# A change to a kernel

A Trainium2 kernel in raw Bass. Each change is traced through the code before it is run; then its result is given, and at the end why.

## The inputs

From the reference program:

~~~python
kernel_name = 'mk_seq_preln_d2_jaxref_r8_9f8cfd'
~~~

The reference program's inputs, by name, type and shape:

~~~text
L0_attn_x: float32 [4, 512, 256]
L0_attn_q_kernel: float32 [16, 256, 128]
L0_attn_kv_kernel: float32 [2, 8, 256, 128]
L0_attn_out_kernel: float32 [16, 128, 256]
L0_attn_q_norm_scale: float32 [128]
L0_attn_k_norm_scale: float32 [128]
L0_ffn_gate_w: float32 [16, 256]
L0_ffn_w1: float32 [16, 352, 256]
L0_ffn_w2: float32 [16, 256, 176]
L0_ffn_shared_w1: float32 [704, 256]
L0_ffn_shared_w2: float32 [256, 352]
L1_attn_Wq: float32 [256, 256]
L1_attn_Wk: float32 [256, 256]
L1_attn_Wv: float32 [256, 256]
L1_attn_Wo: float32 [256, 256]
L1_attn_bo: float32 [256]
L1_ffn_w1: float32 [1024, 256]
L1_ffn_b1: float32 [1024]
L1_ffn_w2: float32 [256, 1024]
L1_ffn_b2: float32 [256]
~~~

## The kernel

This version passes the check below. Parts that the changes do not touch are left out, as marked.

~~~python
from contextlib import ExitStack
import concourse.bass as bass
from concourse import mybir
F32 = mybir.dt.float32
F32R = mybir.dt.float32r
BF16 = mybir.dt.bfloat16
ALU = mybir.AluOpType
ACT = mybir.ActivationFunctionType
AX = mybir.AxisListType
I32 = mybir.dt.int32
P = 128
BATCHES, SEQ, D = 4, 512, 256
TT = SEQ // P
KT = D // P
NTILES = BATCHES * TT
LN_EPS = 1e-5
HEADS0, KV0, HD0 = 16, 8, 128
RMS_EPS = 1e-6
ATTN_SCALE0 = 0.08838834764831845
GROUPS = KV0
STEPS = GROUPS * TT
OLDER_STEPS = STEPS - GROUPS
K_RING, V_RING, PROB_RING, PART_RING = 2 * GROUPS, 4 * GROUPS, 4, 4
LAST_LAG = 10
FILL_STEPS = 2 * GROUPS
CHUNKS, STAGES = GROUPS + 4, 3
EXPERTS, INTER, TOP_K, SHARED = 16, 176, 6, 352
FEATS = EXPERTS * INTER + SHARED
FT = -(-FEATS // P)
ROUTE, ROUTED = 18, 17
SHARED_TILES = SHARED // P
WEIGHTED = FT - SHARED_TILES
C_RING = 3
SG_RING = 3
PIECE = 32
HEADS1, HD1 = 16, 16
PAIRS = HEADS1 // 2
HEADS_T = P // HD1
PAIRS_T = HEADS_T // 2
VW = 32
MAX_ROW = 48
STACK_RING = 4
COPIES = ((0, 0, 1), (0, 1, 0))
STACK_ROWS, HEAD_ROWS = 3 * HD1, 64
STACKED = 2 * 16
KEPT_COPIES = 2 * 3 * 16
S1_RING = 3
SCALE1 = 0.25
RAW_USES, FIRST_USES, LAST_USES = 8, 4, 6
DFF = 1024
HT = DFF // P
H_RING = 3
QUANT_EPS = 1e-8
WABS_PARTS, TERN_PARTS, SIGN_PARTS = 4, 4, 2
def build(nc, dram, out):
    with ExitStack() as ctx:
        def sem(name):
            return ctx.enter_context(nc.semaphore(name))
        def sb(name, shape, dt=F32, where=None):
            return (where or ctx).enter_context(nc.sbuf_tensor(name, shape, dt))
        ps = ctx.enter_context(nc.psum_tensor("ps", [P, 8, 512], F32))
# ... lines 62 to 89 left out
        nmax = sb("nmax", [P, 2, 2], where=part_a)
        psums = sb("psums", [P, 2, 2], where=part_a)
        rsums = sb("rsums", [P, 2, 2], where=part_a)
        prob = yT[:].rearrange("p a (b h f) -> p (a b) h f", b=2, h=2)
        probT = sb("probT", [P, 2, 2, P], where=part_a)
        parted = sb("parted", [P, PART_RING, 2, 2, P], where=part_a)
        enc = [sb(f"enc_{part}", [P, 2, 2 * P], F32R, part_a) for part in ("hi", "lo")]
        rope1 = sb("rope1", [P, 2, 3 * P], where=part_a)
        rope2 = sb("rope2", [P, 2, 3 * P], where=part_a)
        qkn = sb("qkn", [P, 2, 3 * P], where=part_a)
        cos_in, sin_in = (yT[:, i, :].rearrange("p (t f) -> p t f", t=TT) for i in range(2))
        sq = rope2
        stage = x_res[:, TT:NTILES, :].rearrange("p (s a) d -> p s (a d)", s=STAGES)
        part_a.close()
        part_b = ExitStack()
        w1moe = [sb(f"w1moe_{part}", [P, FT, KT, 2, P], F32R, part_b) for part in ("hi", "lo")]
        w2moe = [sb(f"w2moe_{part}", [P, FT, D], F32R, part_b) for part in ("hi", "lo")]
        gate = sb("gate", [P, KT, 2, EXPERTS], F32R, part_b)
        w2_in = sb("w2_in", [P, 2, D], where=part_b)
        w1_in = yT[:].rearrange("p s (c h f) -> p s c h f", c=KT, h=2)
        c_rows = sb("c_rows", [P, C_RING, SEQ], where=part_b)
        sb("gap_b0", [P, 64], where=part_b)
        lg = sb("lg", [P, TT, EXPERTS], where=part_b)
        gmax = sb("gmax", [P, TT], where=part_b)
        gate_in = lg[:, 0:KT, :]
        gsum = sb("gsum", [P, TT], where=part_b)
        ginv = sb("ginv", [P, TT], where=part_b)
        gprob = sb("gprob", [P, TT, EXPERTS + 2], where=part_b)
        gtop = sb("gtop", [P, TT, 8], where=part_b)
        gmark = sb("gmark", [P, TT, EXPERTS + 2], where=part_b)
        gexp = gmark[:, :, 0:EXPERTS]
        gmask = lg
        comb = sb("comb", [P, TT, PIECE], where=part_b)
        cT = xn[0:PIECE, 0:2, :].rearrange("p a d -> p (a d)")
        sb("gap_b1", [P, 256], where=part_b)
        sg = sb("sg", [P, SG_RING, SEQ], where=part_b)
        moe_act = [sb(f"moe_act_{part}", [P, 2, SEQ], F32R, part_b) for part in ("hi", "lo")]
        part_b.close()
        part_c = ExitStack()
        wqk1 = [sb(f"wqk1_{part}", [P, KT, 2 * D], F32R, part_c) for part in ("hi", "lo")]
        wqk1_in = sb("wqk1_in", [P, KT * 2 * D], where=part_c)
        wv1 = [sb(f"wv1_{part}", [P, KT, D], F32R, part_c) for part in ("hi", "lo")]
        wv1_in = sb("wv1_in", [P, KT * D], where=part_c)
        wo1 = sb("wo1", [P, KT, D], where=part_c)
        bo1 = sb("bo1", [P, D], where=part_c)
        b1m = sb("b1m", [P, HT], where=part_c)
        wabs = sb("wabs", [P, 2 * WABS_PARTS], where=part_c)
        wsum = sb("wsum", [P, 2], where=part_c)
        wscl = sb("wscl", [P, 2], where=part_c)
        whalf = sb("whalf", [P, 2], where=part_c)
        wmhalf = sb("wmhalf", [P, 2], where=part_c)
        xnT1 = [sb(f"xnT1_{part}", [P, KT, SEQ], F32R, part_c) for part in ("hi", "lo")]
        wm1 = sb("wm1", [P, KT, DFF], where=part_c)
        wm2 = sb("wm2", [P, HT, D], where=part_c)
        oT1 = sb("oT1", [P, 2, SEQ], where=part_c)
        oinv = sb("oinv", [P, 2, TT, 4], where=part_c)
        ones = sb("ones", [P, P], where=part_c)
        sb("gap_c1", [P, 48], where=part_c)
        qk1 = [sb(f"qk1_{part}", [P, 2, 2, SEQ], F32R, part_c) for part in ("hi", "lo")]
        qst = sb("qst", [P, STACK_RING, SEQ], F32R, part_c)
        kst = sb("kst", [P, STACK_RING, SEQ], F32R, part_c)
        v1 = sb("v1", [P, TT, HEADS1 * VW], where=part_c)
        nm1 = sb("nm1", [P, 2, TT, P], where=part_c)
        qsm = sb("qsm", [P, 2, SEQ], F32R, part_c)
        raw = sb("raw", [P, 2, SEQ], where=part_c)
        otok = sb("otok", [P, TT, D], where=part_c)
        oTn = sb("oTn", [P, KT, SEQ], where=part_c)
        pT1 = sb("pT1", [P, 2, 4, TT, SEQ], where=part_c)
        b2r = sb("b2r", [P, D], where=part_c)
        part_c.close()
        part_d = ExitStack()
        wneg = sb("wneg", [P, 2, KT * DFF], where=part_d)
        part_d.close()
        hact = sb("hact", [P, H_RING, SEQ], where=part_d)
        hact2 = [sb(f"hact_{part}", [P, H_RING, SEQ], F32R, part_d) for part in ("hi", "lo")]
        sb("gap_d", [P, 8192], where=part_d)
        wt1 = sb("wt1", [P, KT, DFF], F32R, part_d)
        wt2 = sb("wt2", [P, HT, D], F32R, part_d)
        part_d.close()
        x_loaded = [sem(f"x_loaded{i}") for i in range(3)]
        consts_loaded = sem("consts_loaded")
        tables_loaded = sem("tables_loaded")
        chunk_loaded = [sem(f"chunk_loaded{i}") for i in range(STAGES)]
        gate_loaded = sem("gate_loaded")
        comb_kept = sem("comb_kept")
        c_loaded = [sem(f"c_loaded{i}") for i in range(C_RING)]
        moe_loaded = [sem(f"moe_loaded{i}") for i in range(2)]
        moe_high, moe_split = sem("moe_high"), sem("moe_split")
        gate_high, gate_split = sem("gate_high"), sem("gate_split")
# ... lines 179 to 193 left out
        projected, squared, v0_kept = sem("projected"), sem("squared"), sem("v0_kept")
# ... lines 195 to 200 left out
        prob_turned, probT_ready, probT_parted = sem("prob_turned"), sem("probT_ready"), sem("probT_parted")
        attended, enc_high, enc_split = sem("attended"), sem("enc_high"), sem("enc_split")
        heads_used, out0_added = sem("heads_used"), sem("out0_added")
# ... lines 204 to 215 left out
        bias_added, bias2_added = sem("bias_added"), sem("bias2_added")
# ... lines 217 to 226 left out
        block = ctx.enter_context(nc.Block())
        def wait(eng, s, value):
            if not (isinstance(value, int) and value <= 0):
                eng.wait_ge(s, value)
        def alone(m):
            return m % STEPS < GROUPS
        def with_older(m):
            return m // STEPS * OLDER_STEPS + max(m % STEPS - GROUPS + 1, 0)
# ... lines 235 to 237 left out
        def slot_age(j):
            age = 1
            while sg_slot(j - age) != sg_slot(j):
                age += 1
            return age
        def owners(m):
            owner = [EXPERTS if f < SHARED else min((f - SHARED) // INTER, EXPERTS - 1) for f in range(m * P, m * P + P)]
            starts = [f for f in range(P) if f == 0 or owner[f] != owner[f - 1]]
            return [(owner[f], f, end) for f, end in zip(starts, starts[1:] + [P])]
        c_slot = lambda m: (m - SHARED_TILES) % C_RING
        def c_count(m):
            return 16 * sum(len(owners(i)) for i in range(SHARED_TILES, m + 1) if c_slot(i) == c_slot(m))
        C_COUNTS = [max(c_count(m) for m in range(SHARED_TILES, FT) if c_slot(m) == s) for s in range(C_RING)]
        def c_last(b, m):
            before = [i for i in range(SHARED_TILES, FT) if c_slot(i) == c_slot(m)]
            at = before.index(m)
            return b * WEIGHTED + before[at - 1] - SHARED_TILES + 1 if at else (b - 1) * WEIGHTED + before[-1] - SHARED_TILES + 1
        def s1_slot(p):
            return 1 if p % (2 * TT * PAIRS) == 2 * TT * PAIRS - 1 else p % (2 * TT * PAIRS) % S1_RING
        def s1_age(p):
            age = 1
            while s1_slot(p - age) != s1_slot(p):
                age += 1
            return age
        def raw_before(b):
            if isinstance(b, int) and b in (0, BATCHES):
                return -2 if b == 0 else FIRST_USES + RAW_USES * (BATCHES - 2) + LAST_USES
            return b * RAW_USES - (RAW_USES - FIRST_USES)
        MLP_LATER = {(2, 1): 3, (2, 4): 4, (2, 6): 5, (3, 0): 6, (3, 2): 7, (3, 7): 8}
        MLP_AFTER = {(0, 3): 0, (0, 7): 1, (1, 6): 2, **MLP_LATER}
        GELU_AFTER = {(1, 4): 0, (1, 5): 1, (1, 7): 2, **MLP_LATER}
        TAIL1 = 4
        SCALES_AT = (4, 5)
        SUM_AT = {(n, i): 2 * n + i // 4 for n in range(4) for i in (2, 6)}
        TERN_AT = {(5 + q // 3, 1 + 2 * (q % 3)): q for q in range(2 * TERN_PARTS)}
# ... lines 273 to 276 left out
        def _(sp):
            sp.dma_start(ident[:], dram["c_ident"]).then_inc(consts_loaded, 16)
            sp.dma_start(x_res[:, 0, :], dram["x"][0, 0:P]).then_inc(x_loaded[0], 16)
            def load_chunk(j):
                if j >= STAGES + GROUPS:
                    sp.wait_ge(wo_split, j - STAGES - GROUPS + 1)
                elif j >= STAGES:
                    sp.wait_ge(wqkv_split, j - STAGES + 1)
                src = dram["wqkv"][:, j] if j < GROUPS else dram["wo0"][:, 4 * (j - GROUPS):4 * (j - GROUPS) + 4, :]
                sp.dma_start(stage[:, j % STAGES, :], src.rearrange("p c f -> p (c f)")).then_inc(chunk_loaded[j % STAGES], 16)
            load_chunk(0)
            load_chunk(1)
            sp.dma_start(qks[:, 0:2, :], dram["qs"].unsqueeze(0).unsqueeze(0).to_broadcast((P, 2, P))
                         ).then_inc(tables_loaded, 16)
            sp.dma_start(qks[:, 2, :], dram["ks"].unsqueeze(0).to_broadcast((P, P))).then_inc(tables_loaded, 16)
            sp.dma_start(cos_in, dram["c_cos"]).then_inc(tables_loaded, 16)
            sp.dma_start(sin_in, dram["c_sin"]).then_inc(tables_loaded, 16)
            sp.dma_start(older[:], dram["c_older"]).then_inc(older_loaded, 16)
            for j in range(2, STAGES):
                load_chunk(j)
            sp.dma_start(x_res[:, 1:TT, :], dram["x"][0, P:SEQ].rearrange("(t p) d -> p t d", p=P)).then_inc(x_loaded[1], 16)
            for j in range(STAGES, CHUNKS):
                load_chunk(j)
            sp.wait_ge(wo_split, CHUNKS - GROUPS)
            sp.dma_start(x_res[:, TT:NTILES, :], dram["x"][1:BATCHES].rearrange("b (t p) d -> p (b t) d", p=P)
                         ).then_inc(x_loaded[2], 16)
            for which in range(2):
                sp.dma_start(copies[:, which, :, STACK_ROWS:HEAD_ROWS, :],
                             dram["c_rows"][which].unsqueeze(0).unsqueeze(0).to_broadcast(
                                 (2, HEADS_T, HEAD_ROWS - STACK_ROWS, SEQ))).then_inc(rows_kept, 16)
            wait(sp, out0_added, BATCHES * TT)
            sp.dma_start(gate_in, dram["gate"]).then_inc(gate_loaded, 16)
            def keep_comb(b):
                sp.wait_ge(route_step, b * ROUTE + (3 + ROUTE))
                sp.dma_start(comb_rows[b], cT[0:EXPERTS + 1, :]).then_inc(comb_kept, 16)
                sp.wait_ge(comb_kept, 16 * (b + 1))
            def spread_rows(b, m):
                if b >= 1 or m >= SHARED_TILES + C_RING:
                    sp.wait_ge(weighted, c_last(b, m))
                for row, first, end in owners(m):
                    sp.dma_start(c_rows[first:end, c_slot(m), :],
                                 comb_rows[b, row].unsqueeze(0).to_broadcast((end - first, SEQ))
                                 ).then_inc(c_loaded[c_slot(m)], 16)
            def keep_copies(b, tile):
                if b >= 1:
                    for s in range(STACK_RING):
                        sp.wait_ge(stacked[s], STACKED * (2 * (b - 1) + tile + 1))
                for which in range(2):
                    if b == 0:
                        sp.wait_ge(qk1_split, 2 * tile + which + 1)
                    else:
                        sp.wait_ge(raw_used, (raw_before(b) if tile else raw_before(b - 1) + 4) + which + 1)
                    for copy, part in enumerate(COPIES[which]):
                        sp.dma_start(copies[tile, which, :, copy * HD1:(copy + 1) * HD1, :],
                                     qk1[part][:, tile, which, :].bitcast(F32)).then_inc(copies_kept[tile], 16)
            def stack_pair(b, n):
                k = b * PAIRS + n
                if n % PAIRS_T == 0:
                    sp.wait_ge(copies_kept[n // PAIRS_T], KEPT_COPIES * (b + 1))
                if k >= STACK_RING:
                    sp.wait_ge(st_ready, (k - STACK_RING + 1) * 2 * TT)
                for which, dst in enumerate((qst, kst)):
                    h = n % PAIRS_T * 2
                    sp.dma_start(dst[:, n % STACK_RING, :].bitcast(F32),
                                 copies[n // PAIRS_T, which, h:h + 2].rearrange("h r f -> (h r) f")
                                 ).then_inc(stacked[n % STACK_RING], 16)
            for j in range(FT + 4):
                if j < FT:
                    if j >= 2:
                        sp.wait_ge(moe_split, j - 1)
                    sp.dma_start(w1_in[:, j % 2], dram["w1moe"][:, j]).then_inc(moe_loaded[j % 2], 16)
                    sp.dma_start(w2_in[:, j % 2, :], dram["w2moe"][:, j]).then_inc(moe_loaded[j % 2], 16)
                if j == SHARED_TILES + 4:
                    keep_comb(0)
                if j >= SHARED_TILES + 4:
                    spread_rows(0, j - 4)
            for b in range(1, BATCHES):
                keep_comb(b)
                for m in range(SHARED_TILES, FT):
                    if b == BATCHES - 1 and m == 12:
                        sp.wait_ge(gu_ready, b * FT + 11)
                        sp.dma_start(wqk1_in[:], dram["wqk1"]).then_inc(wqk1_loaded, 16)
                        sp.dma_start(wv1_in[:], dram["wv1"]).then_inc(wv1_loaded, 16)
                        sp.dma_start(wo1[:], dram["wo1"]).then_inc(c_rest_loaded, 16)
                        sp.dma_start(bo1[:], dram["bo1"].unsqueeze(0).to_broadcast((P, D))).then_inc(c_rest_loaded, 16)
                    spread_rows(b, m)
                    if b == BATCHES - 1:
                        if m == 21:
                            sp.wait_ge(rows_kept, 2 * 16)
                            keep_copies(0, 0)
                        if m == 22:
                            stack_pair(0, 0)
                            stack_pair(0, 1)
                        if m == 23:
                            keep_copies(0, 1)
            for b in range(BATCHES):
                if b >= 1:
                    keep_copies(b, 0)
                for n in range(2 if b == 0 else 0, PAIRS):
                    if b >= 1 and n == PAIRS_T:
                        keep_copies(b, 1)
                    stack_pair(b, n)
            sp.dma_start(b2r[:], dram["b2"].unsqueeze(0).to_broadcast((P, D))).then_inc(b2_loaded, 16)
            for b in range(BATCHES):
                for half in range(2):
                    t = 2 * half
                    sp.wait_ge(y_added, (BATCHES + b) * TT + t + 2)
                    sp.dma_start(out[b, t * P:(t + 2) * P].rearrange("(t p) d -> p t d", p=P),
                                 x_res[:, b * TT + t:b * TT + t + 2, :]).then_inc(out_stored, 16)
            sp.wait_ge(out_stored, 16 * 2 * BATCHES)
        @block.gpsimd
        def _(pool):
            nc.gpsimd.memset(minus_half[:], -0.5).then_inc(half_set, 1)
            nc.gpsimd.memset(eps_sum[:], HD0 * RMS_EPS).then_inc(half_set, 1)
            pool.dma_start(ident_b[:], dram["c_ident"]).then_inc(masks_loaded, 16)
            pool.dma_start(causal[:], dram["c_causal"]).then_inc(masks_loaded, 16)
            pool.wait_ge(half_set, 2)
            def rstd(i):
                pool.wait_ge(ln_var, i + 1)
                nc.gpsimd.tensor_tensor(ln_rs[:], ln_ve[:], minus_half[:, 0:TT], ALU.pow).then_inc(ln_rstd, 1)
            def tile_rms(b, t):
                pool.wait_ge(tile_var, b * TT + t + 1)
                nc.gpsimd.tensor_tensor(ln_rs[:, t % TT:t % TT + 1], ln_ve[:, t % TT:t % TT + 1], minus_half[:, 0:1], ALU.pow
                                        ).then_inc(tile_rstd, 1)
            def split_wo(j):
                pool.wait_ge(chunk_high, j + 1)
                c = 4 * (j - GROUPS)
                nc.gpsimd.tensor_tensor(wo[1][:, c:c + 4, :].rearrange("p h f -> p (h f)"), stage[:, j % STAGES, :],
                                        wo[0][:, c:c + 4, :].rearrange("p h f -> p (h f)"), ALU.subtract).then_inc(wo_split, 1)
            def part_probT(b, n, new, old):
                m = n - 7
# ... lines 408 to 431 left out
            def tables(t):
                h2 = HD0 // 2
                three = lambda table, half: table[:, t:t + 1, half].to_broadcast((P, 3, half.stop - half.start))
                nc.gpsimd.tensor_tensor(cos3[:, t], three(cos_in, slice(0, HD0)), qks[:], ALU.mult).then_inc(tables_ready, 1)
                nc.gpsimd.tensor_tensor(sin3[:, t, :, 0:h2], three(sin_in, slice(0, h2)), qks[:, :, h2:HD0], ALU.mult
                                        ).then_inc(tables_ready, 1)
                nc.gpsimd.tensor_tensor(sin3[:, t, :, h2:HD0], three(sin_in, slice(h2, HD0)), qks[:, :, 0:h2], ALU.mult
                                        ).then_inc(tables_ready, 1)
# ... lines 440 to 454 left out
            for n in range(LAST_LAG):
                part_probT(BATCHES, n, False, True)
            pool.wait_ge(out0_added, BATCHES * TT)
            for i in range(1, BATCHES + 1):
                rstd(i)
            def add_bias(b):
                xs = x_res[:, b * TT:(b + 1) * TT, :]
                nc.gpsimd.tensor_tensor(xs, xs, bo1[:].unsqueeze(1).to_broadcast((P, TT, D)), ALU.add
                                        ).then_inc(bias_added, 1)
            pool.wait_ge(gu_ready, (BATCHES - 1) * FT + 21)
            nc.gpsimd.memset(v1[:], 0.0).then_inc(c_consts_ready, 1)
# ... lines 466 to 474 left out
            def norm_apply(i, b):
                pool.wait_ge(xn_turned, i * KT + 1)
                pool.wait_ge(ln_rstd, i + 1)
                for t in range(TT):
                    nc.gpsimd.tensor_scalar(xn[:, t, :], x_res[:, b * TT + t, :], bn_mv[:, t, 0:1], ln_rs[:, t:t + 1],
                                            ALU.subtract, ALU.mult).then_inc(xn_ready, 1)
            def low_part(b, off, parts, high, highs):
                pool.wait_ge(raw_kept, raw_before(b) + off + 1)
                pool.wait_ge(high, highs)
                nc.gpsimd.tensor_tensor(parts[1], raw[:, off % 2, :], parts[0], ALU.subtract).then_inc(raw_used, 1)
            def low_tile(b, off, batch, tile, which):
                low_part(b, off, [x[:, tile, which, :] for x in qk1], qk1_high, batch * 4 + 2 * tile + which + 1)
            def add_out(b, off, half):
                pool.wait_ge(raw_kept, raw_before(b) + off + 1)
                xs = x_res[:, (b - 1) * TT + 2 * half:(b - 1) * TT + 2 * half + 2, :].rearrange("p t d -> p (t d)")
                nc.gpsimd.tensor_tensor(xs, raw[:, off % 2, :], xs, ALU.add).then_inc(raw_used, 1)
            def sign_weights():
                pool.wait_ge(quant_step, 2 * WABS_PARTS + 5)
                for q in range(2 * SIGN_PARTS):
                    i, at = q // SIGN_PARTS, slice(q % SIGN_PARTS * (KT * DFF // SIGN_PARTS),
                                                   (q % SIGN_PARTS + 1) * (KT * DFF // SIGN_PARTS))
                    nc.gpsimd.tensor_scalar(wneg[:, i, at], (wm1, wm2)[i][:].rearrange("p a f -> p (a f)")[:, at],
                                            wmhalf[:, i:i + 1], None, ALU.is_lt).then_inc(below_ready, 1)
            for b in range(BATCHES):
# ... lines 499 to 506 left out
                if b + 1 < BATCHES:
                    pool.wait_ge(xn_ready, i * TT + TT)
                    add_bias(b + 1)
                    name, dst = (("wm1", wm1), ("wm2", wm2), ("b1m", b1m))[b]
                    pool.dma_start(dst[:], dram[name]).then_inc(wd_loaded, 16)
                for c in range(KT):
                    low_part(b, 2 + c, [x[:, c, :] for x in xnT], xnT_high, i * KT + c + 1)
# ... lines 514 to 523 left out
            def add_bias2(b):
                pool.wait_ge(xn_ready, (2 * BATCHES + b) * TT + TT)
                xs = x_res[:, b * TT:(b + 1) * TT, :]
                nc.gpsimd.tensor_tensor(xs, xs, b2r[:].unsqueeze(1).to_broadcast((P, TT, D)), ALU.add
                                        ).then_inc(bias2_added, 1)
# ... lines 529 to 538 left out
        def _(dve):
            V = nc.vector
            def x_tile(b, t):
                return x_res[:, bass.ds(b * TT + t, 1), :].rearrange("p a d -> p (a d)")
            def norm_stats(i, b, tiles=range(TT)):
                for t in tiles:
                    V.bn_stats(bn_st[:, t, :], x_tile(b, t)).then_inc(ln_stats, 1)
                if TT - 1 in tiles:
                    dve.wait_ge(ln_stats, i * TT + TT)
                    V.memset(spare[:, 0:1], 0.0)
                    for t in range(TT):
                        V.bn_aggr(bn_mv[:, t, :], bn_st[:, t, :]).then_inc(ln_aggr, 1)
                    dve.wait_ge(ln_aggr, i * TT + TT)
                    V.tensor_scalar(ln_ve[:], bn_mv[:, :, 1], LN_EPS, None, ALU.add).then_inc(ln_var, 1)
            def norm_apply(i, b, tiles=range(TT)):
                if 0 in tiles:
                    dve.wait_ge(ln_rstd, i + 1)
                    dve.wait_ge(xn_turned, i * KT + 1)
                for t in tiles:
                    V.tensor_scalar(xn[:, t, :], x_tile(b, t), bn_mv[:, t, 0:1], ln_rs[:, t:t + 1],
                                    ALU.subtract, ALU.mult).then_inc(xn_ready, 1)
            def split_xnT(i):
                for c in range(KT):
                    dve.wait_ge(xnT_high, i * KT + c + 1)
                    V.tensor_tensor(xnT[1][:, c, :], ps[:, c, :], xnT[0][:, c, :], ALU.subtract
                                    ).then_inc(xnT_ready, 1)
            V.memset(spare[:, 0:1], 0.0).then_inc(xn_turned, 1)
            def tile_stats_of(b, t):
                i = t % TT
                V.bn_stats(bn_st[:, i, :], x_tile(b, t)).then_inc(tile_stats, 1)
                dve.wait_ge(tile_stats, b * TT + t + 1)
                V.memset(spare[:, 0:1], 0.0)
                V.bn_aggr(bn_mv[:, i, :], bn_st[:, i, :]).then_inc(tile_aggr, 1)
                dve.wait_ge(tile_aggr, b * TT + t + 1)
                V.tensor_scalar(ln_ve[:, i:i + 1], bn_mv[:, i, 1:2], LN_EPS, None, ALU.add).then_inc(tile_var, 1)
            def tile_apply(b, t):
                i = t % TT
                dve.wait_ge(tile_rstd, b * TT + t + 1)
                V.tensor_scalar(xn[:, i, :], x_tile(b, t), bn_mv[:, i, 0:1], ln_rs[:, i:i + 1],
                                ALU.subtract, ALU.mult).then_inc(tile_normed, 1)
            def tile_low(b, t):
                at = slice(t % TT * P, (t % TT + 1) * P)
                dve.wait_ge(tile_high, b * TT + t + 1)
                V.tensor_tensor(xnT[1][:, :, at], ps[:, 2, 0:D].rearrange("p (c f) -> p c f", c=KT), xnT[0][:, :, at],
                                ALU.subtract).then_inc(tile_ready, 1)
# ... lines 584 to 586 left out
            def split_wqkv(g):
                dve.wait_ge(chunk_high, g + 1)
                V.tensor_tensor(wqkv[1][:, g].rearrange("p c f -> p (c f)"), stage[:, g % STAGES, :],
                                wqkv[0][:, g].rearrange("p c f -> p (c f)"), ALU.subtract).then_inc(wqkv_split, 1)
# ... lines 591 to 598 left out
            def turned_in(table, half):
                return table[:, 0:1, half].to_broadcast((P, 3, H2))
# ... lines 601 to 608 left out
            def attention_step(b, n, new, old, following):
# ... lines 610 to 684 left out
                if valid(m) and m % GROUPS == GROUPS - 1:
                    dve.wait_ge(heads_used, k0 + m + 1)
                    V.tensor_tensor(x_tile(b, m // GROUPS), ps[:, 7, 0:D], x_tile(b, m // GROUPS), ALU.add
                                    ).then_inc(out0_added, 1)
            dve.wait_ge(older_loaded, 16)
            for n in range(STEPS):
# ... lines 691 to 696 left out
            for n in range(STEPS):
                attention_step(BATCHES - 1, n, True, True, False)
                if n == STEPS - 7:
                    dve.wait_ge(out0_added, TT)
                    norm_stats(0, 0)
                if n == STEPS - 4:
# ... lines 703 to 709 left out
            dve.wait_ge(route_step, 2)
            V.memset(comb[:, :, EXPERTS:EXPERTS + 1], 1.0).then_inc(route_step, 1)
            dve.wait_ge(route_step, 3)
            def route(b, ahead):
                links = [0 if ahead else ROUTED]
                def link(ins, wait_now=True):
                    links[0] += 1
                    ins.then_inc(route_step, 1)
                    if wait_now:
                        dve.wait_ge(route_step, b * ROUTE + (3 + links[0]))
# ... lines 720 to 744 left out
            def add_out(b):
                dve.wait_ge(y_used, b * FT + FT)
                for t in range(TT):
                    V.tensor_tensor(x_tile(b, t), ps[:, 4 + t // 2, (t % 2) * D:(t % 2 + 1) * D], x_tile(b, t),
                                    ALU.add).then_inc(y_added, 1)
            def expert_step(b, j, new, old, first=False, last=False):
# ... lines 751 to 757 left out
                def gated():
                    dve.wait_ge(silu_ready, b * FT + j + 1)
                    s = sg_slot(j)
                    V.tensor_tensor(sg[:, s, :], ps[:, 2 + j % 2, :], sg[:, s, :], ALU.mult).then_inc(gated_ready, 1)
                m = weighted_tile(j)
                if m is not None and (new if m >= 0 else old):
# ... lines 764 to 772 left out
                    V.tensor_tensor(moe_act[1][:, m % FT % 2, :], sg[:, s, :], moe_act[0][:, m % FT % 2, :],
                                    ALU.subtract).then_inc(act_ready, 1)
                    if new and j == FT and not last:
                        split_xnT(b + 1)
# ... lines 777 to 786 left out
            def split_moe(j):
                dve.wait_ge(moe_high, j + 1)
                V.tensor_tensor(w1moe[1][:, j], w1_in[:, j % 2], w1moe[0][:, j], ALU.subtract)
                V.tensor_tensor(w2moe[1][:, j, :], w2_in[:, j % 2, :], w2moe[0][:, j, :], ALU.subtract
                                ).then_inc(moe_split, 1)
            def split_weights(count, w, w_in):
                dve.wait_ge(wc_high, count)
                V.tensor_tensor(w[1][:].rearrange("p c f -> p (c f)"), w_in[:], w[0][:].rearrange("p c f -> p (c f)"),
                                ALU.subtract).then_inc(wc_split, 1)
            def split_tile(b, tile, which, bank=0):
                dve.wait_ge(qk1_high, b * 4 + (2 * tile + which + 1))
                V.tensor_tensor(qk1[1][:, tile, which, :], ps[:, bank, :], qk1[0][:, tile, which, :], ALU.subtract
                                ).then_inc(qk1_split, 1)
            def first_heads(j):
                if j in (16, 17):
                    c = j - 16
                    dve.wait_ge(xnT_high, BATCHES * KT + c + 1)
                    V.tensor_tensor(xnT1[1][:, c, :], ps[:, 6, :], xnT1[0][:, c, :], ALU.subtract
                                    ).then_inc(xnT_ready, 1)
                if j in (18, 19, 20, 21):
                    split_tile(0, (j - 18) // 2, (j - 18) % 2, 6)
            dve.wait_ge(gate_high, 1)
            V.tensor_tensor(gate[:, :, 1, :], gate_in, gate[:, :, 0, :], ALU.subtract).then_inc(gate_split, 1)
            split_moe(0)
            split_moe(1)
            for j in range(FT + 1):
                expert_step(0, j, True, False, True)
            for b in range(1, BATCHES - 1):
                for j in range(FT + 1):
                    expert_step(b, j, True, True)
            for j in range(FT + 1):
                expert_step(BATCHES - 1, j, True, True, False, True)
                if j == 14:
                    split_weights(1, wqk1, wqk1_in)
                if j == 15:
                    split_weights(2, wv1, wv1_in)
            def pair_step(b, n, new, old, following, places=range(2 * TT)):
                kb, kq, i_next = b * PAIRS, b * (PAIRS // 2), b + BATCHES + 1
# ... lines 825 to 862 left out
            def ternary_scales():
                dve.wait_ge(wabs_summed, 1)
                V.reduce_sum(wsum[:], ps[:, 0, 0:2 * WABS_PARTS].rearrange("p (i q) -> p i q", i=2), AX.X
                             ).then_inc(quant_step, 1)
                dve.wait_ge(quant_step, 2 * WABS_PARTS + 2)
                V.tensor_scalar(wscl[:], wsum[:], 1.0 / (DFF * D), QUANT_EPS, ALU.mult, ALU.max
                                ).then_inc(quant_step, 1)
                dve.wait_ge(quant_step, 2 * WABS_PARTS + 3)
                V.tensor_scalar(whalf[:], wscl[:], 0.5, None, ALU.mult).then_inc(quant_step, 1)
                V.tensor_scalar(wmhalf[:], wscl[:], -0.5, None, ALU.mult).then_inc(quant_step, 1)
                dve.wait_ge(quant_step, 2 * WABS_PARTS + 5)
            def weight_sums(q):
                i, wide = q // WABS_PARTS, KT * DFF // WABS_PARTS
                V.tensor_reduce(wabs[:, q:q + 1], flat[i][:, q % WABS_PARTS * wide:(q % WABS_PARTS + 1) * wide],
                                AX.X, ALU.add, apply_absolute_value=True).then_inc(quant_step, 1)
            def ternary_weights(q):
                i, wide = q // TERN_PARTS, KT * DFF // TERN_PARTS
                at = slice(q % TERN_PARTS * wide, (q % TERN_PARTS + 1) * wide)
                dve.wait_ge(below_ready, q * SIGN_PARTS // TERN_PARTS + 1)
                V.scalar_tensor_tensor(tern[i][:, at], flat[i][:, at], whalf[:, i:i + 1], wneg[:, i, at],
                                       ALU.is_gt, ALU.subtract).then_inc(quantized, 1)
            V.memset(ones[:], 1.0).then_inc(quant_step, 1)
            expert_step(BATCHES, 0, False, True)
# ... lines 886 to 940 left out
        def _(act):
            A = nc.scalar.activation
            def keep_xnT(i):
                for c in range(KT):
                    act.wait_ge(xn_turned, i * KT + c + 2)
                    A(xnT[0][:, c, :], ps[:, c, :], ACT.Copy).then_inc(xnT_high, 1)
            def tile_keep(b, t):
                at = slice(t % TT * P, (t % TT + 1) * P)
                act.wait_ge(tile_turned, b * TT + t + 1)
                A(xnT[0][:, :, at], ps[:, 2, 0:D].rearrange("p (c f) -> p c f", c=KT), ACT.Copy).then_inc(tile_high, 1)
            def split_chunk(j):
                act.wait_ge(chunk_loaded[j % STAGES], 16 * (j // STAGES + 1))
                dst = wqkv[0][:, j].rearrange("p c f -> p (c f)") if j < GROUPS else (
                    wo[0][:, 4 * (j - GROUPS):4 * (j - GROUPS) + 4, :].rearrange("p h f -> p (h f)"))
                A(dst, stage[:, j % STAGES, :], ACT.Copy).then_inc(chunk_high, 1)
            split_chunk(0)
            tile_keep(0, 0)
            split_chunk(1)
            def attention_step(b, n, new, old, following):
# ... lines 960 to 962 left out
                if valid(m):
                    k, s = k0 + m, m % 2
                    act.wait_ge(prob_turned, k + 1)
                    if old or m >= 2:
                        act.wait_ge(attended, k - 1)
                    if old or m >= 3:
                        act.wait_ge(probT_parted, b * OLDER_STEPS + with_older(m - 2))
                    A(probT[:, s], ps[:, 5, 0:2 * P].rearrange("p (h f) -> p h f", h=2), ACT.Copy).then_inc(probT_ready, 1)
                m = n - 9
                if valid(m):
                    k, s = k0 + m, m % 2
                    act.wait_ge(attended, k + 1)
                    if old or m >= 2:
                        act.wait_ge(heads_used, k - 1)
                    A(enc[0][:, s, :], ps[:, 6, 0:2 * P], ACT.Copy).then_inc(enc_high, 1)
                if new:
                    k, s = k0 + n, n % 2
                    act.wait_ge(projected, k + 1)
                    if old or n >= 2:
                        act.wait_ge(rotated, k - 1)
                    A(sq[:, s, :], ps[:, s, 0:3 * P], ACT.Square).then_inc(squared, 1)
                    if old:
                        act.wait_ge(attended, k - V_RING + GROUPS + 1)
                    A(v0[:, n % V_RING, :], ps[:, s, 3 * P:4 * P], ACT.Copy).then_inc(v0_kept, 1)
                m = n - 2
                if valid(m):
# ... lines 989 to 1002 left out
                if valid(m):
# ... lines 1004 to 1009 left out
                    if old or m >= PROB_RING:
                        act.wait_ge(prob_turned, k - PROB_RING + 1)
                    for h in range(2):
                        ins = A(prob[:, m % PROB_RING, h, :], ps[:, 3 + s, (2 * h + 1) * P:(2 * h + 2) * P], ACT.Exp,
# ... lines 1014 to 1028 left out
            def split_moe(j):
                act.wait_ge(moe_loaded[j % 2], 32 * (j // 2 + 1))
                A(w1moe[0][:, j], w1_in[:, j % 2], ACT.Copy)
                A(w2moe[0][:, j, :], w2_in[:, j % 2, :], ACT.Copy).then_inc(moe_high, 1)
            def expert_step(b, j, new, old, first=False, last=False):
                if first and j + 2 < FT:
                    split_moe(j + 2)
                m = weighted_tile(j)
                if m is not None and (new if m >= 0 else old):
# ... lines 1038 to 1043 left out
                    if old or m >= 2:
                        act.wait_ge(y_used, k - age + 1)
                    A(moe_act[0][:, m % FT % 2, :], sg[:, sg_slot(m), :], ACT.Copy).then_inc(act_high, 1)
                if last:
                    first_heads(j - 1)
                if new and j == FT and not last:
                    keep_xnT(b + 1)
                if new and j == 0:
                    act.wait_ge(route_step, b * ROUTE + 3 + 3)
                    A(gexp, lg[:], ACT.Exp).then_inc(gate_exp, 1)
                if new and j < FT:
                    silu(b, j, old)
            def silu(b, j, old):
                k, age = b * FT + j, slot_age(j)
                act.wait_ge(gu_ready, k + 1)
                if old or j >= age:
                    act.wait_ge(act_ready, k - age + 1)
                A(sg[:, sg_slot(j), :], ps[:, j % 2, :], ACT.Silu).then_inc(silu_ready, 1)
            def split_weights(loaded, w, w_in):
                act.wait_ge(loaded, 16)
                A(w[0][:].rearrange("p c f -> p (c f)"), w_in[:], ACT.Copy).then_inc(wc_high, 1)
            def split_tile(b, tile, which, bank=0, old=True):
                if old and which == 0:
                    act.wait_ge(copies_kept[tile], KEPT_COPIES * b)
                act.wait_ge(qk1_ready, b * 4 + (2 * tile + which + 1))
                A(qk1[0][:, tile, which, :], ps[:, bank, :], ACT.Copy).then_inc(qk1_high, 1)
            def keep_values(b, half, old, bank=0):
                if old and half == 0:
                    act.wait_ge(o1_ready, b * (PAIRS // 2))
                act.wait_ge(v_ready, 2 * b + half + 1)
                A(v1[:, 2 * half:2 * half + 2, :].rearrange("p t (h c) -> p t h c", h=HEADS1)[:, :, :, 0:HD1],
                  ps[:, bank, :].rearrange("p (t h c) -> p t h c", t=2, h=HEADS1), ACT.Copy).then_inc(v_kept, 1)
            def first_heads(j):
                if j in (16, 17):
                    c = j - 16
                    act.wait_ge(xn_turned, BATCHES * KT + c + 2)
                    A(xnT1[0][:, c, :], ps[:, 6, :], ACT.Copy).then_inc(xnT_high, 1)
                if j in (18, 19, 20, 21):
                    split_tile(0, (j - 18) // 2, (j - 18) % 2, 6, False)
                if j in (22, 23):
                    act.wait_ge(c_consts_ready, 2)
                    keep_values(0, j - 22, False, 6)
            act.wait_ge(gate_loaded, 16)
            A(gate[:, :, 0, :], gate_in, ACT.Copy).then_inc(gate_high, 1)
            split_moe(0)
            split_moe(1)
            for j in range(FT + 1):
                expert_step(0, j, True, False, True)
            for b in range(1, BATCHES - 1):
                for j in range(FT + 1):
                    expert_step(b, j, True, True)
            for j in range(FT + 1):
                expert_step(BATCHES - 1, j, True, True, False, True)
                if j == 13:
                    split_weights(wqk1_loaded, wqk1, wqk1_in)
                if j == 14:
                    split_weights(wv1_loaded, wv1, wv1_in)
            expert_step(BATCHES, 0, False, True)
            expert_step(BATCHES, 1, False, True)
            def keep_raw(b, off):
                wait(act, raw_used, raw_before(b) + off - 1)
                A(raw[:, off % 2, :], ps[:, 0, :], ACT.Copy).then_inc(raw_kept, 1)
            def pair_step(b, n, new, old, following, places=range(2 * TT)):
                kb, kq = b * PAIRS, b * (PAIRS // 2)
                valid = lambda m: new if m >= 0 else old
                for i in places:
# ... lines 1110 to 1123 left out
                    if old and (n, i) in (((3, 2), (3, 4)) if new else ((3, 0), (3, 2))):
                        c = i // 2 - 1 if new else i // 2
                        act.wait_ge(on_turned, KT * b - 1 + c)
                        A(oTn[:, c, :], ps[:, 0, :], ACT.Copy).then_inc(oTn_ready, 1)
                    if new and (n, i) in ((3, 6), (4, 0)):
                        j, c = b + BATCHES + 1, n - 3
                        act.wait_ge(xn_turned, j * KT + c + 2)
                        A(xnT[0][:, c, :], ps[:, 0, :], ACT.Copy).then_inc(xnT_high, 1)
                        keep_raw(b, 2 + c)
                    if following and (n, i) in ((4, 5), (5, 3)):
# ... lines 1134 to 1139 left out
                    if n % 2 == 0 and i == 4 and valid((n - 4) // 2):
                        u = (n - 4) // 2
                        act.wait_ge(o1_ready, kq + u + 1)
                        if old or u >= 2:
                            act.wait_ge(o1_turned, kq + u - 1)
                        A(oT1[:, u % 2, :], ps[:, 6, :], ACT.Copy).then_inc(oT1_kept, 1)
            act.wait_ge(c_rest_loaded, 2 * 16)
            for n in range(PAIRS):
# ... lines 1148 to 1154 left out
            def mlp_step(b, f, new, old, following):
                if new and f < HT:
# ... lines 1157 to 1162 left out
                    if old or f >= age:
                        act.wait_ge(h_used, k - age + 1)
                    A(hact2[0][:, s, :], hact[:, s, :], ACT.Copy).then_inc(h_high, 1)
                if following and f == HT:
                    keep_xnT(b + 2 * BATCHES + 1)
# ... lines 1168 to 1178 left out
        def _(pe):
            MM, T = nc.tensor.matmul, nc.tensor.transpose
            def split_product(out, left, right, first, last):
                MM(out, left[0], right[1], start=first, stop=False, skip_group_check=True)
                MM(out, left[1], right[0], start=False, stop=False, skip_group_check=True)
                return MM(out, left[0], right[0], start=False, stop=last, skip_group_check=True)
            def turn_xn(i):
                pe.wait_ge(xn_ready, i * TT + TT)
                for c in range(KT):
                    for t in range(TT):
                        ins = T(ps[:, c, t * P:(t + 1) * P], xn[:, t, c * P:(c + 1) * P], ident[:])
                    ins.then_inc(xn_turned, 1)
            pe.wait_ge(consts_loaded, 16)
            def turn_tile(b, t):
                i = t % TT
                pe.wait_ge(tile_normed, b * TT + t + 1)
                for c in range(KT):
                    ins = T(ps[:, 2, c * P:(c + 1) * P], xn[:, i, c * P:(c + 1) * P], ident[:])
                ins.then_inc(tile_turned, 1)
# ... lines 1198 to 1301 left out
                def down(m):
                    pe.wait_ge(act_ready, b * FT + m + 1)
                    if old and m == 0:
                        pe.wait_ge(y_added, b * TT)
                    for t in range(TT):
                        ins = split_product(ps[:, 4 + t // 2, t % 2 * D:(t % 2 + 1) * D],
                                            [a[:, m % FT % 2, t * P:(t + 1) * P] for a in moe_act],
                                            [w[:, m % FT, :] for w in w2moe],
                                            m % FT == 0 and t % 2 == 0, m % FT == FT - 1 and t % 2 == 1)
                    ins.then_inc(y_used, 1)
# ... lines 1312 to 1353 left out
            def project_tile(b, tile, which, bank=0, xnT=xnT):
                at = which * D + tile * P
                for c in range(KT):
                    ins = split_product(ps[:, bank, :], [w[:, c, at:at + P] for w in wqk1],
                                        [x[:, c, :] for x in xnT], c == 0, c == KT - 1)
                ins.then_inc(qk1_ready, 1)
            def project_values(b, half, bank=0, xnT=xnT):
                for t in (2 * half, 2 * half + 1):
                    for c in range(KT):
                        ins = split_product(ps[:, bank, t % 2 * D:(t % 2 + 1) * D], [x[:, c, t * P:(t + 1) * P] for x in xnT],
                                            [w[:, c, :] for w in wv1], c == 0, c == KT - 1)
                ins.then_inc(v_ready, 1)
            def turn_chunk(i, c):
                if c == 0:
                    pe.wait_ge(xn_ready, i * TT + TT)
                for t in range(TT):
                    ins = T(ps[:, 0, t * P:(t + 1) * P], xn[:, t, c * P:(c + 1) * P], ident[:])
                ins.then_inc(xn_turned, 1)
            def turn_out(b, c):
                for t in range(TT):
                    ins = T(ps[:, 0, t * P:(t + 1) * P], otok[:, t, c * P:(c + 1) * P], ident[:])
                ins.then_inc(on_turned, 1)
            def project_out(b, half):
                for t in (2 * half, 2 * half + 1):
                    for c in range(KT):
                        ins = MM(ps[:, 0, (t % 2) * D:(t % 2 + 1) * D],
                                 oTn[:, c, t * P:(t + 1) * P], wo1[:, c, :], start=c == 0, stop=c == KT - 1)
                ins.then_inc(out1_ready, 1)
# ... lines 1382 to 1582 left out
def kernel(**inputs):
# ... lines 1584 to 1586 left out
    def tiles(a, k):
        return np.ascontiguousarray(a.reshape(k, P, -1).transpose(1, 0, 2))
# ... lines 1589 to 1608 left out
    arrays["gate"] = tiles(g["L0_ffn_gate_w"].T, KT)
# ... lines 1610 to 1631 left out
    feeds, dram = {}, {}
    for name, a in arrays.items():
        a = np.ascontiguousarray(a)
        feeds[f"in_{name}"] = a
        dram[name] = nc.dram_tensor(f"in_{name}", a.shape, mybir.dt.from_np(a.dtype), kind="ExternalInput").ap()
    dram["copies"] = nc.dram_tensor("copies", (2, 2, HEADS_T, HEAD_ROWS, SEQ), F32, kind="Internal").ap()
    dram["comb_rows"] = nc.dram_tensor("comb_rows", (BATCHES, EXPERTS + 1, SEQ), F32, kind="Internal").ap()
    out = nc.dram_tensor("out_x", (BATCHES, SEQ, D), F32, kind="ExternalOutput").ap()
# ... lines 1640 to 1643 left out
~~~

## The check

Each version is built for the chip and then run in the instruction-level simulator with its race detector on. The run must end, and the outputs must be finite and agree with the reference within bounds. A version can fail by a data race, a semaphore race, a deadlock, NaN or inf, wrong values, a read of memory that it has not written, or a refusal by the build. The simulator fills memory that was never written with NaN and refuses most reads of bytes that still belong to an earlier tile.

## Change 1, to the kernel above

~~~diff
--- before.py
+++ after.py
@@ -102,16 +102,16 @@
         stage = x_res[:, TT:NTILES, :].rearrange("p (s a) d -> p s (a d)", s=STAGES)
         part_a.close()
         part_b = ExitStack()
+        gate = sb("gate", [P, KT, 2, EXPERTS], F32R, part_b)
+        gate_in = sb("gate_in", [P, KT, EXPERTS], where=part_b)
         w1moe = [sb(f"w1moe_{part}", [P, FT, KT, 2, P], F32R, part_b) for part in ("hi", "lo")]
         w2moe = [sb(f"w2moe_{part}", [P, FT, D], F32R, part_b) for part in ("hi", "lo")]
-        gate = sb("gate", [P, KT, 2, EXPERTS], F32R, part_b)
         w2_in = sb("w2_in", [P, 2, D], where=part_b)
         w1_in = yT[:].rearrange("p s (c h f) -> p s c h f", c=KT, h=2)
         c_rows = sb("c_rows", [P, C_RING, SEQ], where=part_b)
-        sb("gap_b0", [P, 64], where=part_b)
+        sb("gap_b0", [P, 32], where=part_b)
         lg = sb("lg", [P, TT, EXPERTS], where=part_b)
         gmax = sb("gmax", [P, TT], where=part_b)
-        gate_in = lg[:, 0:KT, :]
         gsum = sb("gsum", [P, TT], where=part_b)
         ginv = sb("ginv", [P, TT], where=part_b)
         gprob = sb("gprob", [P, TT, EXPERTS + 2], where=part_b)
@@ -144,7 +144,7 @@
         oT1 = sb("oT1", [P, 2, SEQ], where=part_c)
         oinv = sb("oinv", [P, 2, TT, 4], where=part_c)
         ones = sb("ones", [P, P], where=part_c)
-        sb("gap_c1", [P, 48], where=part_c)
+        sb("gap_c1", [P, 144], where=part_c)
         qk1 = [sb(f"qk1_{part}", [P, 2, 2, SEQ], F32R, part_c) for part in ("hi", "lo")]
         qst = sb("qst", [P, STACK_RING, SEQ], F32R, part_c)
         kst = sb("kst", [P, STACK_RING, SEQ], F32R, part_c)
@@ -155,7 +155,7 @@
         otok = sb("otok", [P, TT, D], where=part_c)
         oTn = sb("oTn", [P, KT, SEQ], where=part_c)
         pT1 = sb("pT1", [P, 2, 4, TT, SEQ], where=part_c)
-        b2r = sb("b2r", [P, D], where=part_c)
+        b2r = bo1
         part_c.close()
         part_d = ExitStack()
         wneg = sb("wneg", [P, 2, KT * DFF], where=part_d)
@@ -304,8 +304,12 @@
                 sp.dma_start(copies[:, which, :, STACK_ROWS:HEAD_ROWS, :],
                              dram["c_rows"][which].unsqueeze(0).unsqueeze(0).to_broadcast(
                                  (2, HEADS_T, HEAD_ROWS - STACK_ROWS, SEQ))).then_inc(rows_kept, 16)
-            wait(sp, out0_added, BATCHES * TT)
-            sp.dma_start(gate_in, dram["gate"]).then_inc(gate_loaded, 16)
+            sp.wait_ge(projected, BATCHES * STEPS)
+            sp.dma_start(gate_in[:], dram["gate"]).then_inc(gate_loaded, 16)
+            sp.wait_ge(prob_turned, BATCHES * STEPS)
+            for j in range(2):
+                sp.dma_start(w1_in[:, j], dram["w1moe"][:, j]).then_inc(moe_loaded[j], 16)
+            sp.wait_ge(out0_added, BATCHES * TT)
             def keep_comb(b):
                 sp.wait_ge(route_step, b * ROUTE + (3 + ROUTE))
                 sp.dma_start(comb_rows[b], cT[0:EXPERTS + 1, :]).then_inc(comb_kept, 16)
@@ -344,7 +348,7 @@
                 if j < FT:
                     if j >= 2:
                         sp.wait_ge(moe_split, j - 1)
-                    sp.dma_start(w1_in[:, j % 2], dram["w1moe"][:, j]).then_inc(moe_loaded[j % 2], 16)
+                        sp.dma_start(w1_in[:, j % 2], dram["w1moe"][:, j]).then_inc(moe_loaded[j % 2], 16)
                     sp.dma_start(w2_in[:, j % 2, :], dram["w2moe"][:, j]).then_inc(moe_loaded[j % 2], 16)
                 if j == SHARED_TILES + 4:
                     keep_comb(0)
@@ -376,6 +380,7 @@
                     if b >= 1 and n == PAIRS_T:
                         keep_copies(b, 1)
                     stack_pair(b, n)
+            sp.wait_ge(bias_added, BATCHES)
             sp.dma_start(b2r[:], dram["b2"].unsqueeze(0).to_broadcast((P, D))).then_inc(b2_loaded, 16)
             for b in range(BATCHES):
                 for half in range(2):
@@ -806,7 +811,7 @@
                 if j in (18, 19, 20, 21):
                     split_tile(0, (j - 18) // 2, (j - 18) % 2, 6)
             dve.wait_ge(gate_high, 1)
-            V.tensor_tensor(gate[:, :, 1, :], gate_in, gate[:, :, 0, :], ALU.subtract).then_inc(gate_split, 1)
+            V.tensor_tensor(gate[:, :, 1, :], gate_in[:], gate[:, :, 0, :], ALU.subtract).then_inc(gate_split, 1)
             split_moe(0)
             split_moe(1)
             for j in range(FT + 1):
@@ -1084,7 +1089,7 @@
                     act.wait_ge(c_consts_ready, 2)
                     keep_values(0, j - 22, False, 6)
             act.wait_ge(gate_loaded, 16)
-            A(gate[:, :, 0, :], gate_in, ACT.Copy).then_inc(gate_high, 1)
+            A(gate[:, :, 0, :], gate_in[:], ACT.Copy).then_inc(gate_high, 1)
             split_moe(0)
             split_moe(1)
             for j in range(FT + 1):
~~~

### Trace

1. Hunks in order.
 - part_b: `gate` moves to the front, `gate_in` becomes its own `[P, KT, EXPERTS]` tensor, `gap_b0` goes 64 to 32, and the `lg` alias is dropped.
 - part_c: `gap_c1` goes 48 to 144, and `b2r = bo1` replaces a tensor.
 - SP: the gate load waits on `projected`, the first two `w1_in` loads wait on `prob_turned`, then `out0_added` is waited.
 - SP MoE loop: the `w1_in` load sits under `j >= 2`.
 - SP end: a `bias_added` wait before the `b2r` load.
 - DVE and ACT: `gate_in[:]` as operand.

2. part_b offsets, in bytes per partition from the common base. FEATS = 16*176+352 = 3168, so FT = 25.
 - Before: w1moe hi 0..51200, lo ..102400, w2moe ..153600, gate ..153856, w2_in ..155904, c_rows ..162048, gap ..162304.
 - After: gate 0..256, gate_in ..384, w1moe hi ..51584, lo ..102784, w2moe ..153984, w2_in ..156032, c_rows ..162176, gap (128) ..162304.
 - `lg` and everything after it keep their addresses, so that part of the layout does not grow.

3. part_c offsets, counting small tensors as 32 B each (an assumption; it makes the old qk1 start coincide with wt1).
 - wqk1 0..8192, wqk1_in ..12288, wv1 ..16384, wv1_in ..18432, wo1 ..20480, bo1 ..21504, b1m to wmhalf ..21696, xnT1 ..29888, wm1 ..38080, wm2 ..46272, oT1 ..50368, oinv ..50496, ones ..51008.
 - The old gap ended at 51200; the new one ends at 51584, exactly where w1moe lo now starts.
 - qk1 to pT1 therefore keep their old relation to w1moe lo and w2moe. The part ends at 178560, against 179200 before.

4. Does a part_c load now hit a w1moe hi tile still in use? Tile m now starts at 384+2048m.
 - `wqk1_in` to `bo1` span 8192..21504: the tail of tile 3 to the first part of tile 10. The load waits `gu_ready >= b * FT + 11`, which covers tiles 0..10 of the last batch.
 - xnT1 (written at j = 16, 17) now touches tiles 10..14, no later than before. Moving the tiles up only puts fixed buffers over earlier tiles. This closes.

5. Does wqk1 hi (0..4096) overwrite `gate` too early? This overlap is new.
 - ACT writes wqk1 hi at j == 13 of batch 3, after `wqk1_loaded`.
 - SP issues that load after `keep_comb(3)`, whose wait is `route_step >= 3*18+21 = 75`, the end of batch 3's routing. Batch 3's gate products have been consumed by then, and no later batch is routed.
 - The chain route_step, SP, wqk1_loaded, ACT orders the write.

6. Does pT1, shifted 384, meet new part_b buffers? It starts at 113024, with 2048 B pieces.
 - Pieces from 153984 are w2_in exactly, then 156032, 158080 and 160128 are the three c_rows slots exactly.
 - The next, 162176..164224, holds lg to comb; before, it was 161792..163840, with a c_rows tail too.
 - Later pieces: 164224 and 166272 touch sg0 and sg1; 168320 sg1/sg2; 170368 sg2/moe_act hi; 172416 hi; 174464 hi1/lo0; 176512 lo0/lo1. Each set of buffers is the same as before, or smaller. No new neighbour appears.

7. part_d: hact and hact2 take 0..18432, wneg 0..16384; neither reaches bo1 at 20480. gap_d is 18432..51200, wt1 51200..59392, wt2 59392..67584.
 - wt1 used to equal qk1 hi; now wt2's first 384 B lie on qk1 hi's tail. Could a ternary write beat a copy out of qk1?
 - `ternary_weights` runs q = 0 at (5,1), q = 4 at (6,3), in DVE order. Pairs 4 and up of the last batch are stacked only after `copies_kept` reaches its count for tile 1, covering hi and lo.
 - The shift only makes each q cover earlier bytes of qk1, so each byte is overwritten at the same q or a later one. `ones` ends at 51008, below wt1. The pair_step waits are left out, but no write becomes earlier for any byte.

8. `b2r = bo1`: who still reads bo1? The printed reader is `add_bias`.
 - The loop calls it for b+1 = 1, 2, 3, giving 3 increments. The fourth, batch 0, has to be in the left-out lines 466 to 474; `sp.wait_ge(bias_added, BATCHES)` rests on that.
 - Batch 0 needs the same bias and the loop does not add it, so a call there is consistent.
 - At 4 every bo1 read has completed. The wait comes after all stack_pair work, so nothing Pool needs for those calls stands behind it. `add_bias2` reads the same bytes as the new load; its `b2_loaded` wait is not printed and not altered.

9. Early gate load: `projected` is counted k+1 with k up to 127, so 128 is the final value.
 - gate_in lies at 256..384 of part_a's space. Which part_a tensor starts there is left out (lines 62 to 89). The wait fits wqkv, read by the projections, and group 0 is read for the last time before 128.
 - ACT's write of `gate` follows `gate_loaded`; DVE's follows `gate_high`. Both land in bytes 0..256 of the same place.

10. Early `w1_in` load onto yT, which `prob` and the cos/sin inputs alias.
 - Tables are done long before. ACT writes prob by Exp, and PE transposes it with `prob_turned` k+1. The last value is 128, on the completed last transpose. Earlier writes of prob precede their transposes, and probT is a separate tensor.
 - Afterwards yT has no printed user but w1_in.

11. `moe_loaded` counts: sem 0 gets 16 (w1, j=0) early and 16 (w2, j=0) after `out0_added`.
 - ACT's `split_moe(0)` waits 32, so it cannot pass on w1 alone, and writing w1moe over part_a stays behind the end of attention. j = 1 is the same on sem 1.
 - j = 2 loads after `moe_split >= 1`, reaching 64; j = 24 is issued after 23, reaching 16*26 = 416 = 32*13. `w2_in` keeps that wait, as it stands above it in SP order.

12. Deadlock on SP? All attention loads were issued before these waits, and projected, prob_turned and out0_added need nothing behind them. Operands: `gate_in[:]` is an F32 SBUF tensor `[P,2,16]`, matching `gate[:, :, 0, :]`, legal on ACT and DVE.

13. Weighing: nothing printed breaks. The riskiest new access is the gate_in load at the front of part_a's space, closed by `sp.wait_ge(projected, BATCHES * STEPS)` if wqkv stands there; next is the b2 load, closed by the `bias_added` wait. The paddings match the moved sizes to the byte. The forecast is a pass, with the remaining doubt in the left-out allocations and the batch 0 `add_bias` call.

Verdict before the run: it passes the check (chance of passing: 84 in 100).

### Result

The version passed the check.

## Why change 1 passed

A near version read memory that it had not written, or went out of bounds:

~~~text
RuntimeError: Attempt to read data for sbuf tensor w1moe_hi (id: 47) accessed memory that's potentially conflicting with
  - qk1_hi (line 60, 
~~~

From that version to this one:

~~~diff
--- before.py
+++ after.py
@@ -145,5 +145,5 @@
         oinv = sb("oinv", [P, 2, TT, 4], where=part_c)
         ones = sb("ones", [P, P], where=part_c)
-        sb("gap_c1", [P, 48], where=part_c)
+        sb("gap_c1", [P, 144], where=part_c)
         qk1 = [sb(f"qk1_{part}", [P, 2, 2, SEQ], F32R, part_c) for part in ("hi", "lo")]
         qst = sb("qst", [P, STACK_RING, SEQ], F32R, part_c)
@@ -156,5 +156,5 @@
         oTn = sb("oTn", [P, KT, SEQ], where=part_c)
         pT1 = sb("pT1", [P, 2, 4, TT, SEQ], where=part_c)
-        b2r = sb("b2r", [P, D], where=part_c)
+        b2r = bo1
         part_c.close()
         part_d = ExitStack()
@@ -381,4 +381,5 @@
                         keep_copies(b, 1)
                     stack_pair(b, n)
+            sp.wait_ge(bias_added, BATCHES)
             sp.dma_start(b2r[:], dram["b2"].unsqueeze(0).to_broadcast((P, D))).then_inc(b2_loaded, 16)
             for b in range(BATCHES):
~~~

The place most likely to break is the seam between `w1moe_hi` and `qk1`. Moving `gate` (256 B) and `gate_in` (128 B) to the front of part_b pushes `w1moe_hi` from 0..51200 to 384..51584. With `sb("gap_c1", [P, 48], where=part_c)`, `qk1` would start at 51200 and share the last 384 bytes of tile 24 (49536..51584).

ACT's `first_heads(j - 1)` fills `qk1[0]` from step j = 19 of the last batch on (j - 1 = 18), before tile 24's weights are last needed. That is the near version's message: reading `w1moe_hi` meets `qk1_hi`. The instruction pair is likely, as the message names only the tensors.

`sb("gap_c1", [P, 144], where=part_c)` adds 96 floats, 384 B. `qk1_hi` then starts at 51584, on tiles 0..3 of `w1moe_lo`, as in the kernel before the change, where both boundaries were 51200. The other differing lines turn `b2r` into `bo1`, and `sp.wait_ge(bias_added, BATCHES)` orders the second load after the bias additions. The message does not concern them; that version without this wait is not run.

The deciding rule comes from the code and the message: two tensors may share bytes only if the earlier one's reads of those bytes end before the later one's writes to them.

On a chip. No chip run of this version is shown, and a pass in the simulator leaves that open.

The trace in hindsight. The forecast was right. Step 3 decided it: 51008 + 576 = 51584, "exactly where w1moe lo now starts", which is what the near version lacked. Step 13 called the `gate_in` load the riskiest access and mentioned the paddings only in passing, though the near version's failure was at the padding.

The offsets recount, as do 75, 416 and 178560.

Steps 5, 7, 8, 9 and 10 leaned on left-out lines: the route reads, the pair_step waits, batch 0's `add_bias`, part_a's tensor at the front, and the transposes of `prob`. The pass settles in the simulator that these orders hold and that the wait for `bias_added` at 4 is met.

To carry over. When buffers are moved within one of several overlaid allocation stacks, add up the byte ranges in each stack and check that every later-phase buffer still starts on bytes whose last read comes before its first write; a shift of 384 bytes is enough to put a buffer on a tile still to be read.
